# A change to a kernel

A Trainium2 kernel in Tile for eight cores. Each change is traced through the code before it is run; then its result is given, and at the end why.

## The inputs

From the reference program:

~~~python
kernel_name = 'mk_adj_resnorm_d2_adj_256_42c066'
~~~

The reference program's inputs, by name, type and shape, before any split over the cores:

~~~text
x: bfloat16 [16, 1024, 256]
adj: bfloat16 [16, 1024, 1024]
L0_gnn_W: bfloat16 [256, 256]
L0_gnn_a1: bfloat16 [256]
L0_gnn_a2: bfloat16 [256]
L0_gnn_g1: bfloat16 [1024]
L0_gnn_b1: bfloat16 [1024]
L0_gnn_g2: bfloat16 [1024]
L0_gnn_b2: bfloat16 [1024]
L0_gnn_g3: bfloat16 [256]
L0_gnn_b3: bfloat16 [256]
L1_gnn_W: bfloat16 [4, 256, 256]
L1_gnn_w1: bfloat16 [4, 256]
L1_gnn_b1: bfloat16 [4]
L1_gnn_w2: bfloat16 [4, 256]
L1_gnn_b2: bfloat16 [4]
L1_gnn_alpha: bfloat16 [4]
L1_gnn_bias: bfloat16 [4, 256]
~~~

## The kernel

This version passes the check below. Lines that stand in the diff are not repeated here, as marked.

~~~python
import concourse.bass as bass
import concourse.tile as tile
from concourse import mybir
from concourse.masks import make_identity
AF = mybir.ActivationFunctionType
OP = mybir.AluOpType
BF = mybir.dt.bfloat16
F32 = mybir.dt.float32
AX = mybir.AxisListType
N = 1024
NB = 2
NT = 8
F = 256
H = 4
EPS = 1e-5
def input_shard_spec():
    s = (("core_a", "core_b", "hbm"), None, None)
    return {"x": s, "adj": s}
def kernel(tc, ins, outs):
    nc = tc.nc
    GRP = [list(range(8))]
    x, adj, out = ins["x"], ins["adj"], outs[0]
    import contextlib
    with contextlib.ExitStack() as ctx:
        cst = ctx.enter_context(tc.sbuf_pool(name="cst", bufs=1))
# ... lines 26 to 33 stand in the diff
        xT = l0p.tile([128, 2, NB, N], BF, name="xT", tag="xT")
        aT = l0p.tile([128, 4], BF, name="aT")
        W0 = l0p.tile([128, 2, F], BF, name="W0")
        S.dma_start(out=W0[:], in_=ins["L0_gnn_W"].rearrange("(ob p) f -> p ob f", p=128))
        with nc.allow_non_contiguous_dma(reason="256-element vectors"):
            S.dma_start(out=aT[:, 0:2], in_=ins["L0_gnn_a1"].rearrange("(ob p) -> p ob", p=128))
            S.dma_start(out=aT[:, 2:4], in_=ins["L0_gnn_a2"].rearrange("(ob p) -> p ob", p=128))
        for b in range(NB):
            for kb in range(2):
                nc.sync.dma_start_transpose(out=xT[:, kb, b, :], in_=x[b, :, kb * 128 : (kb + 1) * 128])
        prm = l0p.tile([128, 128], BF, name="prm")
        V.memset(prm[:], 0.0)
        r0 = 0
        for nm in ("L0_gnn_g1", "L0_gnn_b1", "L0_gnn_g2", "L0_gnn_b2", "L0_gnn_g3", "L0_gnn_b3"):
            n = 8 if nm[-1] in "12" else 2
# ... lines 49 to 59 stand in the diff
                q.dma_start(out=W1[:, :, h, :], in_=ins["L1_gnn_W"][h].rearrange("(kb p) o -> p kb o", p=128))
            for k, nm in enumerate(("L1_gnn_w1", "L1_gnn_w2")):
# ... lines 62 to 68 stand in the diff
            for jb in range(NT):
                nc.sync.dma_start_transpose(out=adjT[:, b, jb, :], in_=adj[b, :, jb * 128 : (jb + 1) * 128])
        ident = cst.tile([128, 128], BF, name="ident")
# ... lines 72 to 78 stand in the diff
        V.memset(neg1[:], -1.0)
        identf = cst.tile([128, 128], F32, name="identf")
        V.tensor_copy(identf[:], ident[:])
        onesf = cst.tile([128, 128], F32, name="onesf")
        V.memset(onesf[:], 1.0)
        E3 = l0p.tile([128, NB * NT, 3], BF, name="E3")
        V.memset(E3[:, :, 0:1], 1.0)
        T3 = l0p.tile([128, NT, NB, 3], F32, name="T3")
        V.memset(T3[:, :, :, 0:1], float(N))
        def rsqrt(out_ap, in_ap, tmp):
            V.tensor_scalar(tmp, in_ap, EPS, None, ADD)
            G.tensor_tensor(out_ap, tmp, mhalf[:, 0 : in_ap.shape[-1]], OP.pow)
        def last(ap, n):
            if len(ap.shape) == 2:
                return ap.rearrange("p (t o) -> p t o", o=1).to_broadcast([ap.shape[0], ap.shape[1], n])
            return ap.rearrange("p t (b o) -> p t b o", o=1).to_broadcast([ap.shape[0], ap.shape[1], ap.shape[2], n])
        rc1 = l0p.tile([128, 8, 17], F32, name="rc1")
        rc2 = l0p.tile([128, 8, 16], F32, name="rc2")
        rc3 = l0p.tile([128, 8, 4], F32, name="rc3")
        man = contextlib.ExitStack()
        man.enter_context(tc.manual_schedule(engines={ET.PE, ET.Activation, ET.DVE, ET.Pool}))
        cur = []
        def ready(rc):
            cm = tc.collective(replica_groups=GRP, shared_outs=[rc], sems=1)
            cur.append((cm, cm.__enter__()))
        def exchange(rc, pay):
            cm, cc = cur.pop()
            cc.remote_dma_broadcast_einops(rc, pay, remote_sem=cc.sems[0], repeat="R p f -> S p R f")
            cc.wait_inc(cc.sems[0], 16, acquire=[rc])
            cm.__exit__(None, None, None)
        prmT = cst.tile([128, 36], F32, name="prmT")
        g1c, b1c, g2c, b2c = (prmT[:, 8 * k : 8 * k + 8] for k in range(4))
        g3c, b3c = prmT[:, 32:34], prmT[:, 34:36]
        v = l0p.tile([128, 2, 2], F32, name="v")
        vb = l0p.tile([128, 2, 128], BF, name="vb")
        v12 = l0p.tile([128, 2, 2], BF, name="v12")
        W0T = l0p.tile([128, 2, F], BF, name="W0T")
        Wh = l0p.tile([128, NB * NT, F], BF, name="Wh")
        eij = l0p.tile([128, NB * NT, 2], F32, name="eij")
        pe = tc.psum_pool(name="pe", bufs=1)
        pe_ctx = pe
        pe = pe_ctx.__enter__()
        ebc = pe.tile([128, NB, N], F32, name="ebc")
        ejp = pe.tile([128, NB * NT, 2], F32, name="ejp")
        vp = pe.tile([128, 2, 2], F32, name="vp", tag="m")
        for kb in range(2):
            for ob in range(2):
                T.matmul(vp[:, kb, :], W0[:, ob, kb * 128 : (kb + 1) * 128], aT[:, ob : 4 : 2], start=ob == 0, stop=ob == 1)
        V.tensor_copy(v[:], vp[:])
        for kb in range(2):
            V.tensor_scalar(vb[:, kb, :], ones[:], v[:, kb, 0:1], None, MUL)
        V.tensor_copy(v12[:], v[:])
        st = l0p.tile([128, NB, 2, 6], F32, name="st")
        mv = l0p.tile([128, NB, 2], F32, name="mv")
        esb = l0p.tile([128, NB, N], BF, name="esb")
        g = l0p.tile([128, NB, NT], F32, name="g")
        wtp = pe.tile([128, 2, F], BF, name="wtp", tag="tb0")
        for kb in range(2):
            for ob in range(2):
                T.transpose(wtp[:, kb, ob * 128 : (ob + 1) * 128], W0[:, ob, kb * 128 : (kb + 1) * 128], ident[:])
        S.copy(W0T[:], wtp[:])
        for b in range(NB):
            for ih in range(2):
                for kb in range(2):
                    T.matmul(ebc[:, b, ih * 512 : (ih + 1) * 512], vb[:, kb, :], xT[:, kb, b, ih * 512 : (ih + 1) * 512], start=kb == 0, stop=kb == 1)
                V.bn_stats(st[:, b, ih, :], ebc[:, b, ih * 512 : (ih + 1) * 512])
            for jb in range(NT):
                for kb in range(2):
                    T.matmul(ejp[:, b * NT + jb, :], xT[:, kb, b, jb * 128 : (jb + 1) * 128], v12[:, kb, :], start=b == 0 and jb == 0 and kb == 0, stop=kb == 1, skip_group_check=True)
            V.bn_aggr(mv[:, b, :], st[:, b])
            V.tensor_scalar(g[:, b, :], ejp[:, b * NT : (b + 1) * NT, 1], mv[:, b, 0:1], None, ADD)
        ready(rc1[:])
        pay1 = l0p.tile([128, 17], F32, name="pay1")
        g2s = l0p.tile([128, NB, NT], F32, name="g2s")
        V.tensor_tensor(pay1[:, 0:8], g[:, 0, :], g[:, 1, :], ADD)
        V.tensor_tensor(g2s[:], g[:], g[:], MUL)
        V.tensor_tensor(pay1[:, 16:17], mv[:, 0, 1:2], mv[:, 1, 1:2], ADD)
        V.tensor_tensor(pay1[:, 8:16], g2s[:, 0, :], g2s[:, 1, :], ADD)
        exchange(rc1[:], pay1[:])
        load_adj(0)
        late_loads()
        pt = pe.tile([128, 128], BF, name="pt", tag="m")
        T.transpose(pt[:], prm[:], ident[:])
        V.tensor_copy(prmT[:], pt[:, 0:36])
        V.tensor_copy(eij[:], ejp[:])
        ej = eij[:, :, 1].rearrange("p (b t) -> p t b", b=NB)
        S.copy(esb[:, 0, :], ebc[:, 0, :])
        V.tensor_copy(E3[:, :, 1:2], eij[:, :, 0:1])
        V.tensor_tensor(E3[:, :, 2:3], eij[:, :, 0:1], eij[:, :, 0:1], MUL)
        T2 = l0p.tile([128, NB, 2], F32, name="T2")
        V.tensor_scalar(T2[:, :, 0:1], mv[:, :, 0:1], float(N), None, MUL)
        for b in range(NB):
# ... lines 171 to 191 stand in the diff
        var1 = l0p.tile([128, 8], F32, name="var1")
        tmp8 = l0p.tile([128, 8], F32, name="tmp8")
        sj = l0p.tile([128, 8], F32, name="sj")
        cj = l0p.tile([128, NT, NB], F32, name="cj")
        V.tensor_tensor(tmp8[:], s1[:, 0:8], s1[:, 0:8], MUL)
        V.tensor_tensor(var1[:], s1[:, 8:16], tmp8[:], SUB)
        V.tensor_scalar(var1[:], var1[:], s1[:, 16:17], 0.0, ADD, MAX)
        rsqrt(sj[:], var1[:], tmp8[:])
        V.tensor_tensor(cj[:], ej, last(s1[:, 0:8], NB), SUB)
        V.tensor_tensor(sj[:], sj[:], g1c, MUL)
        V.tensor_tensor(cj[:], cj[:], last(sj[:], NB), MUL)
        ss = l0p.tile([128, 8], F32, name="ss")
        V.tensor_scalar(ss[:], sj[:], 0.0, 1e-30, OP.is_equal, MUL)
        V.tensor_tensor(cj[:], cj[:], last(b1c, NB), ADD)
        V.tensor_tensor(ss[:], ss[:], sj[:], ADD)
        rs = l0p.tile([128, 8], F32, name="rs")
        th = l0p.tile([128, NT, NB], F32, name="th")
        thb = l0p.tile([128, NT, NB], BF, name="thb")
        V.reciprocal(rs[:], ss[:])
        V.scalar_tensor_tensor(th[:], cj[:], -1.0, last(rs[:], NB), MUL, MUL)
        V.tensor_scalar(thb[:], th[:], 1e30, -1e30, MIN, MAX)
        tbs = []
        for b in range(NB):
            tbs.append(wk.tile([128, N], BF, name="tbs", tag="tbs"))
            for q in range(2):
                tb = pe.tile([128, 512], F32, name="tb", tag=f"tb{q}")
                for k in range(4):
                    jb = q * 4 + k
                    T.matmul(tb[:, k * 128 : (k + 1) * 128], thb[:, jb, b : b + 1].to_broadcast([128, 128]), ident[:], start=True, stop=True, skip_group_check=True)
                S.copy(tbs[b][:, q * 512 : (q + 1) * 512], tb[:])
        s2j = l0p.tile([128, 8], F32, name="s2j")
        c2 = l0p.tile([128, NT, NB], F32, name="c2")
        V.tensor_scalar(s2j[:], sj[:], 0.2, None, MUL)
        V.tensor_scalar(c2[:], cj[:], 0.2, None, MUL)
        L = big.tile([128, NB, NT, N], BF, name="L")
        zts, z1s = {}, {}
        def lz(k):
# ... lines 229 to 234 stand in the diff
        def lmax(k):
            b, jb = divmod(k, NT)
            V.tensor_tensor(L[:, b, jb, :], L[:, b, jb, :], zts[k][:], MAX)
        pos = l0p.tile([128, 3, 8], F32, name="pos")
        CL = l0p.tile([128, NT, NB, 2], F32, name="CL")
        CQ = l0p.tile([128, NT, NB, 3], F32, name="CQ")
        KT = l0p.tile([128, NT, NB, 3], F32, name="KT")
        K2 = l0p.tile([128, 2, NT], F32, name="K2")
        scj = l0p.tile([128, NT, NB], F32, name="scj")
        V.tensor_scalar(pos[:, 0, :], ss[:], 0.0, 2.0, OP.is_gt, MUL)
        V.tensor_scalar(pos[:, 1, :], pos[:, 0, :], -2.0, 5.0, MUL, ADD)
        V.tensor_scalar(pos[:, 2, :], pos[:, 0, :], -12.0, 25.0, MUL, ADD)
        V.tensor_scalar(pos[:, 0, :], pos[:, 0, :], -1.0, None, ADD)
        V.tensor_copy(CL[:, :, :, 0], cj[:])
        V.tensor_copy(CL[:, :, :, 1], last(sj[:], NB))
        V.tensor_tensor(scj[:], cj[:], last(sj[:], NB), MUL)
        V.tensor_tensor(CQ[:, :, :, 0], cj[:], cj[:], MUL)
        V.tensor_scalar(CQ[:, :, :, 1], scj[:], 2.0, None, MUL)
        V.tensor_tensor(CQ[:, :, :, 2], CL[:, :, :, 1], CL[:, :, :, 1], MUL)
        Sp = pe.tile([128, NT, NB, 3], F32, name="Sp", tag="m")
        npool = 0
        for b in range(NB):
            for ib in range(NT):
                t = b * NT + ib
                M = wk.tile([128, N], BF, name="M", tag="M", bufs=3)
                V.tensor_scalar(M[:], tbs[b][:], eij[:, t, 0:1], None, OP.is_lt)
                for jb in range(NT):
                    T.matmul(Sp[:, jb, b, :], M[:, jb * 128 : (jb + 1) * 128], E3[:, t, :], start=ib == 0 and jb == 0 and b == 0, stop=ib == NT - 1, skip_group_check=True)
                if b == 0 and ib == 0:
                    V.tensor_tensor(KT[:, :, :, 0:2], CL[:], T3[:, :, :, 0:2], MUL)
                    V.tensor_reduce(K2[:, 0, :], KT[:, :, :, 0:2], AX.XY, ADD)
                    V.tensor_tensor(K2[:, 0, :], K2[:, 0, :], pos[:, 1, :], MUL)
                    V.tensor_tensor(KT[:], CQ[:], T3[:], MUL)
                if b == 0 and ib == 1:
                    V.tensor_reduce(K2[:, 1, :], KT[:], AX.XY, ADD)
# ... lines 270 to 280 stand in the diff
        V.tensor_reduce(pay2[:, 0, :], CL[:], AX.XY, ADD)
        V.tensor_reduce(pay2[:, 1, :], CQ[:], AX.XY, ADD)
# ... lines 283 to 295 stand in the diff
        Dj = l0p.tile([128, NT], F32, name="Dj")
        t8b = l0p.tile([128, NT], F32, name="t8b")
        t8c = l0p.tile([128, NT], F32, name="t8c")
        V.tensor_scalar(s2[:, 0, :], s2[:, 0, :], 1.0 / (5 * 16 * N), None, MUL)
        V.tensor_tensor(t8b[:], s2[:, 0, :], s2[:, 0, :], MUL)
# ... lines 301 to 314 stand in the diff
        pay3 = l0p.tile([128, 4], F32, name="pay3")
        hbf = cst.tile([128, 3, H], F32, name="hbf")
# ... lines 317 to 326 stand in the diff
        nps = [pa.tile([128, 2, F], F32, name=f"n{k}") for k in range(7)]
        def sq(b, k):
            sl = slice(b * NT + 2 * k, b * NT + 2 * k + 2)
            if b == 0:
                G.tensor_tensor(h0s[:, sl, :], h0[:, sl, :], h0[:, sl, :], MUL)
            elif k % 2:
                S.activation(h0s[:, sl, :], h0[:, sl, :], AF.Square)
            else:
                V.tensor_tensor(h0s[:, sl, :], h0[:, sl, :], h0[:, sl, :], MUL)
        def evac(b, k, bank):
            sl = slice(b * NT + 2 * k, b * NT + 2 * k + 2)
            if b == 0 or k % 2 == 0:
                V.tensor_tensor(h0[:, sl, :], bank[:], last(rden0[:, sl], F), MUL)
            else:
                for q in range(2):
                    S.activation(h0[:, b * NT + 2 * k + q, :], bank[:, q, :], AF.Copy, scale=rden0[:, b * NT + 2 * k + q : b * NT + 2 * k + q + 1])
            sq(b, k)
        extra = []
        for kb in range(2):
            for q in range(2):
                for h in range(H):
                    extra.append((kb, q, h))
        scr = l0p.tile([128, F], BF, name="scr")
        def do_extra(n):
            for _ in range(n):
                if extra:
                    kb, q, h = extra.pop(0)
                    V.scalar_tensor_tensor(scr[:], W1[:, kb, h, :], 1.0, w12[:, q, h, :], MUL, MUL, accum_out=wf[:, kb, q, h : h + 1])
        V.tensor_copy(hbf[:], hb[:])
        V.tensor_scalar(oma[:], hbf[:, 0], -1.0, 1.0, MUL, ADD)
        V.tensor_tensor(b12[:, 0], hbf[:, 1], hbf[:, 2], ADD)
        for kb in range(2):
# ... lines 359 to 365 stand in the diff
                banks = nps[4:7] + [pa.tile([128, 2, F], F32, name="n0")]
            else:
                banks = nps[0:4]
# ... lines 369 to 380 stand in the diff
                for ib in range(NT):
                    T.matmul(banks[ib // 2][:, ib % 2, :], U[:, jb, ib * 128 : (ib + 1) * 128], Wh[:, b * NT + jb, :], start=jb == 0 and ib % 2 == 0, stop=jb == NT - 1, skip_group_check=True)
            if b == 1:
                ready(rc3[:])
            bsl = slice(b * NT, (b + 1) * NT)
            V.reciprocal(rden0[:, bsl], dps[:, bsl])
            for k in range(4):
                evac(b, k, banks[k])
        do_extra(16)
        sps = pa.tile([128, 4], F32, name="sps", tag="n1")
        for t in range(NB * NT):
            for q in range(4):
                src = (h0, h0s)[q // 2]
# ... lines 394 to 421 stand in the diff
        t4 = l0p.tile([128, 2], F32, name="t4")
        t4b = l0p.tile([128, 2], F32, name="t4b")
        scsh = l0p.tile([128, 4], F32, name="scsh")
        V.tensor_tensor(t4[:], s3[:, 0:2], s3[:, 0:2], MUL)
        V.tensor_tensor(t4[:], s3[:, 2:4], t4[:], SUB)
        V.tensor_scalar(t4[:], t4[:], 0.0, None, MAX)
        rsqrt(scsh[:, 0:2], t4[:], t4b[:])
# ... lines 429 to 439 stand in the diff
        lnmv = cst.tile([128, NB * NT, 2], F32, name="lnmv")
        rstd = cst.tile([128, NB * NT], F32, name="rstd")
        rtmp = cst.tile([128, NB * NT], F32, name="rtmp")
        us, as_, vs = {}, {}, {}
        def ln_a(grp):
            ts_ = slice(grp * 4, grp * 4 + 4)
            us[grp] = u = wk.tile([128, 4, F], BF, name="u0", tag="tbs")
            V.tensor_tensor(u[:], h0[:, ts_, :], bc3[:, 0:1, :].to_broadcast([128, 4, F]), MUL)
            V.tensor_tensor(u[:], u[:], bc3[:, 1:2, :].to_broadcast([128, 4, F]), ADD)
            as_[grp] = a = wk.tile([128, 4, F], BF, name="a0", tag="M", bufs=3)
            S.activation(a[:], u[:], AF.Exp, bias=neg1[:])
        def ln_b(grp):
            ts_ = slice(grp * 4, grp * 4 + 4)
            u, a = us[grp], as_[grp]
            V.tensor_scalar(a[:], a[:], 1.0, None, MIN)
            V.tensor_tensor(u[:], u[:], a[:], MAX)
            vs[grp] = vv = wk.tile([128, 4, F], BF, name="vv", tag="zt", bufs=3)
            V.tensor_tensor(vv[:], u[:], xn[:, ts_, :], ADD)
            for k in range(4):
                t = grp * 4 + k
                V.bn_stats(lnst[:, t, :], vv[:, k, :])
            for k in range(4):
                t = grp * 4 + k
                V.bn_aggr(lnmv[:, t, :], lnst[:, t, :])
            V.tensor_scalar(rtmp[:, ts_], lnmv[:, ts_, 1], EPS, None, ADD)
            G.tensor_tensor(rstd[:, ts_], rtmp[:, ts_], mhalf[:, 0:4], OP.pow)
        def ln_c(grp):
            vv = vs[grp]
# ... lines 468 to 524 stand in the diff
                fp = lp.tile([128, 2, F], F32, name="fp", tag="g")
                for kb in range(2):
                    T.matmul(fp[:].rearrange("p a b -> p (a b)"), x1T[:, kb, b, jb * 128 : (jb + 1) * 128], W1a[:, kb, hf * 2 : hf * 2 + 2, :].rearrange("p a b -> p (a b)"), start=kb == 0, stop=kb == 1)
# ... lines 528 to 534 stand in the diff
            for jb in range(NT):
                for ib in range(NT):
# ... lines 537 to 612 stand in the diff
                    V.tensor_tensor(ee[:], ee[:], u1[:], MAX)
# ... lines 614 to 620 stand in the diff
                        V.bn_stats(lnst[:, t, :], fv[:, k, :])
                        V.bn_aggr(lnmv[:, t, :], lnst[:, t, :])
                    V.tensor_scalar(rtmp[:, ts_], lnmv[:, ts_, 1], EPS, None, ADD)
                    G.tensor_tensor(rstd[:, ts_], rtmp[:, ts_], mhalf[:, 0:4], OP.pow)
                    for k in range(4):
                        t = b * NT + gq * 4 + k
                        V.tensor_scalar(outt[:, t, :], fv[:, k, :], lnmv[:, t, 0:1], rstd[:, t : t + 1], SUB, MUL)
        def send(b):
            with tc.collective(replica_groups=GRP, shared_outs=[rec[b]], sems=1) as cc:
                cc.remote_dma_broadcast_einops(rec[b], outt[:, b * NT : (b + 1) * NT, :].rearrange("p t f -> p (t f)"), remote_sem=cc.sems[0], repeat="R p f -> S R p f")
# ... lines 631 to 644 stand in the diff
        do_VW(0, 1)
        do_fts(0, 1)
        do_P(0, 2)
        do_B(0, 1)
        do_VW(0, 2)
        do_alpha(0, 3)
        do_P(0, 3)
        do_f2(1)
        do_alpha(1, 0)
        do_E(1)
        do_B(0, 2)
        do_VW(0, 3)
        do_fts(1, 0)
        do_VT(1)
        do_P(1, 0)
        do_B(0, 3)
        send(0)
        do_VW(1, 0)
        do_alpha(1, 1)
        do_P(1, 1)
        do_B(1, 0)
        do_VW(1, 1)
        do_fts(1, 1)
        do_alpha(1, 2)
        do_P(1, 2)
        do_B(1, 1)
        do_VW(1, 2)
        do_alpha(1, 3)
        do_P(1, 3)
        do_B(1, 2)
        do_VW(1, 3)
        do_B(1, 3)
        send(1)
~~~

## The check

Each version is built for the chip and then run in the instruction-level simulator with its race detector on. The run must end, and the outputs must be finite and agree with the reference within bounds. A version can fail by a data race, a semaphore race, a deadlock, NaN or inf, wrong values, a read of memory that it has not written, or a refusal by the build. The simulator fills memory that was never written with NaN and refuses most reads of bytes that still belong to an earlier tile. Tile gives a tile its slot at its first write; tiles of one tag take their slots in the order in which the code first writes them, while other ready work may be reordered; a deadlock over slots is found when the kernel is built. The race detector takes semaphore waits and drains, with what follows from them, as order. Queue order serves between TensorE's matmuls and transposes, except in the row-tile case below; on another engine it does not order a compute instruction's write after an earlier compute instruction's read, whatever the distance. It also counts as data races, when nothing orders them, two engines on one PSUM bank and 32-partition quadrant, reads included; two matmuls from different row tiles of one tiling mode into one bank and quadrant; and two Pool instructions in which different Q7 cores both read or both write the same 16 partitions, the cores being counted from each operand's start partition. A wait on an engine's compute instruction covers its earlier compute instructions. Most reads of SBUF or PSUM bytes last written under another tensor's name are refused, padding included.

## Change 1, to the kernel above

~~~diff
--- before.py
+++ after.py
@@ -26,8 +26,10 @@
         big = ctx.enter_context(tc.sbuf_pool(name="big", bufs=1))
         Pp = ctx.enter_context(tc.sbuf_pool(name="Pp", bufs=2))
         l0 = contextlib.ExitStack()
-        l0p = l0.enter_context(tc.sbuf_pool(name="l0p", bufs=1))
-        wk = l0.enter_context(tc.sbuf_pool(name="wk0", bufs=2))
+        l0p = l0.enter_context(tc.sbuf_pool(name="l0p", bufs=1, side="left"))
+        l0r = contextlib.ExitStack()
+        wk = l0r.enter_context(tc.sbuf_pool(name="wk0", bufs=2, side="right"))
+        l0b = l0r.enter_context(tc.sbuf_pool(name="l0b", bufs=1, side="right"))
         ET = mybir.EngineType
         V, G, S, T = nc.vector, nc.gpsimd, nc.scalar, nc.tensor
         MUL, ADD, SUB, MAX, MIN = OP.mult, OP.add, OP.subtract, OP.max, OP.min
@@ -49,11 +51,11 @@
             G.dma_start(out=prm[r0 : r0 + n, :], in_=ins[nm].rearrange("(r c) -> r c", c=128))
             r0 += n
         adjT = big.tile([128, NB, NT, N], BF, name="adjT")
-        xn = l0p.tile([128, NB * NT, F], BF, name="xn")
+        xn = l0b.tile([128, NB * NT, F], BF, name="xn")
         W1 = cst.tile([128, 2, H, F], BF, name="W1")
         w12 = l0p.tile([128, 2, H, F], BF, name="w12")
         hb = l0p.tile([128, 3, H], BF, name="hb")
-        brow = cst.tile([2, H, F], BF, name="brow")
+        bias = cst.tile([128, H, F], BF, name="bias")
         def late_loads():
             q = nc.sync
             for h in range(H):
@@ -62,7 +64,7 @@
                 q.dma_start(out=w12[:, k], in_=ins[nm].rearrange("h o -> (h o)").partition_broadcast(128).rearrange("p (h o) -> p h o", h=H))
             for k, nm in enumerate(("L1_gnn_alpha", "L1_gnn_b1", "L1_gnn_b2")):
                 q.dma_start(out=hb[:, k], in_=ins[nm][:].partition_broadcast(128))
-            q.dma_start(out=brow[1:2], in_=ins["L1_gnn_bias"].rearrange("(o h) f -> o h f", o=1))
+            q.dma_start(out=bias[:], in_=ins["L1_gnn_bias"].rearrange("h o -> (h o)").partition_broadcast(128).rearrange("p (h o) -> p h o", h=H))
             for b in range(NB):
                 q.dma_start(out=xn[:, b * NT : (b + 1) * NT, :], in_=x[b].rearrange("(t p) f -> p t f", p=128))
         def load_adj(b):
@@ -72,7 +74,6 @@
         make_identity(nc, ident[:])
         ones = cst.tile([128, 128], BF, name="ones")
         V.memset(ones[:], 1.0)
-        V.memset(brow[0:1], 1.0)
         mhalf = cst.tile([128, 16], F32, name="mhalf")
         V.memset(mhalf[:], -0.5)
         neg1 = cst.tile([128, 1], F32, name="neg1")
@@ -171,21 +172,15 @@
             V.scalar_tensor_tensor(T2[:, b, 1:2], mv[:, b, 0:1], mv[:, b, 0:1], mv[:, b, 1:2], MUL, ADD)
         V.tensor_scalar(T2[:, :, 1:2], T2[:, :, 1:2], float(N), None, MUL)
         V.tensor_copy(T3[:, :, :, 1:3], T2[:].rearrange("p (o b) c -> p o b c", o=1).to_broadcast([128, NT, NB, 2]))
-        def mk_Wh(t2, eng):
+        S.copy(esb[:, 1, :], ebc[:, 1, :])
+        for t2 in range(NT):
             wp = pe.tile([128, 2, F], F32, name="wp", tag=f"tb{t2 % 2}")
             for k in range(2):
                 t = t2 * 2 + k
                 b, jb = divmod(t, NT)
                 for kb in range(2):
                     T.matmul(wp[:, k, :], xT[:, kb, b, jb * 128 : (jb + 1) * 128], W0T[:, kb, :], start=k == 0 and kb == 0, stop=kb == 1, skip_group_check=True)
-            if eng is S:
-                S.copy(Wh[:, t2 * 2 : t2 * 2 + 2, :], wp[:])
-            else:
-                V.tensor_copy(Wh[:, t2 * 2 : t2 * 2 + 2, :], wp[:])
-        for t2 in range(NT):
-            mk_Wh(t2, S if t2 % 2 else V)
-            if t2 == 3:
-                S.copy(esb[:, 1, :], ebc[:, 1, :])
+            S.copy(Wh[:, t2 * 2 : t2 * 2 + 2, :], wp[:])
         s1 = l0p.tile([128, 17], F32, name="s1")
         V.tensor_reduce(s1[:], rc1[:].rearrange("p r f -> p f r"), AX.X, ADD)
         V.tensor_scalar(s1[:], s1[:], 1.0 / 16, None, MUL)
@@ -229,6 +224,10 @@
             b, jb = divmod(k, NT)
             zts[k] = wk.tile([128, N], BF, name="zt", tag="zt", bufs=3)
             S.activation(zts[k][:], esb[:, b, :], AF.Identity, bias=c2[:, jb, b : b + 1], scale=s2j[:, jb : jb + 1])
+        def lzp(k):
+            b, jb = divmod(k, NT)
+            zts[k] = wk.tile([128, N], BF, name="zt", tag="zt", bufs=3)
+            G.tensor_scalar(zts[k][:], L[:, b, jb, :], 0.2, 0.0, MUL, ADD)
         def lz1(k, eng):
             b, jb = divmod(k, NT)
             eng.tensor_scalar(L[:, b, jb, :], esb[:, b, :], sj[:, jb : jb + 1], cj[:, jb, b : b + 1], MUL, ADD)
@@ -270,11 +269,11 @@
                     V.tensor_tensor(K2[:, 1, :], K2[:, 1, :], pos[:, 2, :], MUL)
                     V.scalar_tensor_tensor(CL[:].rearrange("p t b c -> p t (b c)"), CL[:].rearrange("p t b c -> p t (b c)"), 4.0, last(pos[:, 0, :], 2 * NB), MUL, MUL)
                     V.scalar_tensor_tensor(CQ[:].rearrange("p t b c -> p t (b c)"), CQ[:].rearrange("p t b c -> p t (b c)"), 24.0, last(pos[:, 0, :], 3 * NB), MUL, MUL)
-        NPOOL = (0, 1, 2, 3, 4, 5, 6, 7, 8, 9)
-        NVEC = (10, 11, 12, 13, 14, 15)
-        for k in NPOOL[:7]:
+        for k in range(7):
             lz1(k, G)
         ready(rc2[:])
+        for k in range(10):
+            lz(k)
         pay2 = l0p.tile([128, 2, NT], F32, name="pay2")
         V.tensor_tensor(CL[:], CL[:], Sp[:, :, :, 0:2], MUL)
         V.tensor_tensor(CQ[:], CQ[:], Sp[:], MUL)
@@ -283,13 +282,12 @@
         V.tensor_tensor(pay2[:], pay2[:], K2[:], ADD)
         exchange(rc2[:], pay2[:].rearrange("p s t -> p (s t)"))
         load_adj(1)
-        for k in NPOOL[7:]:
+        for k in (7, 8, 9):
             lz1(k, G)
-        for k in range(8):
-            lz(k)
-            lmax(k)
-            if k >= 2:
-                lz1(NVEC[k - 2], V)
+        lmax(0)
+        lmax(1)
+        for k in (10, 11):
+            lz1(k, V)
         s2 = l0p.tile([128, 2, NT], F32, name="s2")
         V.tensor_reduce(s2[:].rearrange("p s t -> p (s t)"), rc2[:].rearrange("p r f -> p f r"), AX.X, ADD)
         Aj = l0p.tile([128, NT], F32, name="Aj")
@@ -301,14 +299,16 @@
         V.scalar_tensor_tensor(t8b[:], s2[:, 1, :], 1.0 / (25 * 16 * N), t8b[:], MUL, SUB)
         V.tensor_scalar(t8b[:], t8b[:], 0.0, None, MAX)
         rsqrt(Aj[:], t8b[:], t8c[:])
-        for k in (8, 9):
-            lz(k)
-            lmax(k)
+        lmax(2)
+        for k in (12, 13, 14, 15):
+            lz1(k, V)
+        for k in range(10, 16):
+            lzp(k)
         V.tensor_tensor(Aj[:], Aj[:], g2c, MUL)
         V.tensor_tensor(Dj[:], Aj[:], s2[:, 0, :], MUL)
         V.tensor_tensor(Dj[:], b2c, Dj[:], SUB)
         pe_ctx.__exit__(None, None, None)
-        h0 = l0p.tile([128, NB * NT, F], BF, name="h0")
+        h0 = l0b.tile([128, NB * NT, F], BF, name="h0")
         h0s = l0p.tile([128, NB * NT, F], BF, name="h0s", tag="xT")
         rden0 = l0p.tile([128, NB * NT], F32, name="rden0")
         emp = cst.tile([128, NB * NT], F32, name="emp")
@@ -317,10 +317,8 @@
         oma = cst.tile([128, H], F32, name="oma")
         b12 = cst.tile([128, 1, H], F32, name="b12")
         wf = l0p.tile([128, 2, 2, H], F32, name="wf")
-        wf1b = cst.tile([128, 2, H, 128], BF, name="wf1b")
-        wf2 = cst.tile([128, 2, H], BF, name="wf2")
+        wf12 = cst.tile([128, 2, 2, H], BF, name="wf12")
         W1a = cst.tile([128, 2, H, F], BF, name="W1a")
-        W1p = cst.tile([128, 2, H, F], BF, name="W1p")
         pa_ctx = tc.psum_pool(name="pa", bufs=1)
         pa = pa_ctx.__enter__()
         dps = pa.tile([128, NB * NT], F32, name="dps")
@@ -359,7 +357,7 @@
             for h in range(H):
                 G.tensor_scalar(W1a[:, kb, h, :], W1[:, kb, h, :], hbf[:, 0, h : h + 1], 0.0, MUL, ADD)
         bankmap = ([0, 1, 2, 3], [4, 5, 6, 0])
-        rest = list(range(10, 16))
+        rest = list(range(3, 16))
         for b in range(NB):
             U = Pp.tile([128, NT, N], BF, name="P")
             if b == 1:
@@ -369,12 +367,11 @@
             for jb in range(NT):
                 Y = L[:, b, jb, :]
                 S.activation(Y, Y, AF.Exp, bias=Dj[:, jb : jb + 1], scale=Aj[:, jb : jb + 1])
-                if rest:
-                    k = rest.pop(0)
-                    lz(k)
-                    lmax(k)
+                for _ in range(2):
+                    if rest:
+                        lmax(rest.pop(0))
                 V.tensor_tensor(U[:, jb, :], Y, adjT[:, b, jb, :], MUL)
-                if jb >= 2:
+                if b == 1:
                     do_extra(1)
                 for ib in range(NT):
                     T.matmul(dps[:, b * NT + ib : b * NT + ib + 1], Y[:, ib * 128 : (ib + 1) * 128], ones[:, 0:1], start=jb == 0 and ib == 0 and b == 0, stop=jb == NT - 1, skip_group_check=True)
@@ -394,28 +391,12 @@
                 T.matmul(sps[:, q : q + 1], src[:, t, (q % 2) * 128 : (q % 2 + 1) * 128], ones[:, 0:1], start=t == 0 and q == 0, stop=t == NB * NT - 1, skip_group_check=True)
         V.tensor_copy(pay3[:], sps[:])
         exchange(rc3[:], pay3[:])
-        for b in range(NB):
-            for jb in range(4 if b == 0 else 0):
-                S.activation(L[:, b, jb, :], adjT[:, b, jb, :], AF.Exp)
         dgp = pa.tile([128, NB * NT], F32, name="dgp", tag="n2")
         for t in range(NB * NT):
             b, ib = divmod(t, NT)
             for jb in range(NT):
                 T.matmul(dgp[:, t : t + 1], adjT[:, b, jb, ib * 128 : (ib + 1) * 128], ones[:, 0:1], start=t == 0 and jb == 0, stop=jb == NT - 1, skip_group_check=True)
-        for kb in range(2):
-            for h in range(H):
-                V.tensor_scalar(wf1b[:, kb, h, :], ones[:], wf[:, kb, 0, h : h + 1], None, MUL)
-                G.tensor_scalar(W1p[:, kb, h, :], W1[:, kb, h, :], oma[:, h : h + 1], 0.0, MUL, ADD)
-            V.tensor_copy(wf2[:, kb, :], wf[:, kb, 1, :])
-        emp3 = cst.tile([128, NB * NT, 3], BF, name="emp3")
-        V.memset(emp3[:], 1.0)
-        V.tensor_scalar(emp3[:, :, 2], dgp[:], 0.0, None, OP.is_equal)
-        emT = cst.tile([3, NB * NT, 128], BF, name="emT")
-        for q in range(4):
-            ep = pa.tile([3, 512], F32, name="ep", tag=f"n{3 + q % 2}")
-            for k in range(4):
-                T.matmul(ep[:, k * 128 : (k + 1) * 128], emp3[:, q * 4 + k, :], ident[:], start=True, stop=True, skip_group_check=True)
-            V.tensor_copy(emT[:, q * 4 : q * 4 + 4, :].rearrange("p t c -> p (t c)"), ep[:])
+        V.tensor_copy(wf12[:], wf[:])
         s3 = l0p.tile([128, 4], F32, name="s3")
         V.tensor_reduce(s3[:], rc3[:].rearrange("p r f -> p f r"), AX.X, ADD)
         V.tensor_scalar(s3[:], s3[:], 1.0 / (16 * N), None, MUL)
@@ -429,11 +410,18 @@
         V.tensor_tensor(scsh[:, 0:2], scsh[:, 0:2], g3c, MUL)
         V.tensor_tensor(t4[:], scsh[:, 0:2], s3[:, 0:2], MUL)
         V.scalar_tensor_tensor(scsh[:, 2:4], b3c, 1.0, t4[:], ADD, SUB)
-        bc3 = l0p.tile([128, 2, F], BF, name="bc3")
+        bc3 = l0b.tile([128, 2, F], BF, name="bc3")
         bp = pa.tile([128, 512], F32, name="bp", tag="n5")
         for q in range(4):
             T.matmul(bp[:, q * 128 : (q + 1) * 128], scsh[:, q : q + 1].to_broadcast([128, 128]), identf[:], start=True, stop=True, skip_group_check=True)
         S.copy(bc3[:].rearrange("p s f -> p (s f)"), bp[:])
+        V.tensor_scalar(emp[:], dgp[:], 0.0, None, OP.is_equal)
+        pa_ctx.__exit__(None, None, None)
+        man.close()
+        l0.close()
+        l1a = ctx.enter_context(tc.sbuf_pool(name="l1a", bufs=1, side="left"))
+        lp = ctx.enter_context(tc.psum_pool(name="lp", bufs=4))
+        lpn = ctx.enter_context(tc.psum_pool(name="lpn", bufs=2))
         x1 = big.tile([128, NB * NT, F], BF, name="x1")
         x1T = big.tile([128, 2, NB, N], BF, name="x1T")
         lnst = cst.tile([128, NB * NT, 6], F32, name="lnst")
@@ -468,57 +456,43 @@
             for k in range(4):
                 t = grp * 4 + k
                 V.tensor_scalar(x1[:, t, :], vv[:, k, :], lnmv[:, t, 0:1], rstd[:, t : t + 1], SUB, MUL)
-            tp = pa.tile([128, 2, 512], BF, name="tp", tag=f"n{grp % 2}")
+            tp = lp.tile([128, 2, 512], BF, name="tp", tag="g")
             for k in range(4):
                 t = grp * 4 + k
                 for kb in range(2):
                     T.transpose(tp[:, kb, k * 128 : (k + 1) * 128], x1[:, t, kb * 128 : (kb + 1) * 128], ident[:])
             b, ih = divmod(grp, 2)
             S.copy(x1T[:, :, b, ih * 512 : (ih + 1) * 512], tp[:])
-        ln_a(0)
-        ln_a(1)
-        ln_b(0)
-        ln_b(1)
-        ln_c(0)
-        ln_a(2)
-        ln_c(1)
-        ln_a(3)
-        ln_b(2)
-        ln_b(3)
-        ln_c(2)
-        ln_c(3)
-        pa_ctx.__exit__(None, None, None)
-        man.close()
-        l0.close()
-        wk = ctx.enter_context(tc.sbuf_pool(name="wk1", bufs=2))
-        l1p = ctx.enter_context(tc.sbuf_pool(name="l1p", bufs=1))
-        rec = nc.dram_tensor("rec", [NB, 8, 128, NT * F], BF)
-        lp = ctx.enter_context(tc.psum_pool(name="lp", bufs=3))
-        lpn = ctx.enter_context(tc.psum_pool(name="lpn", bufs=5))
         r12 = cst.tile([128, NB * NT, 2, H], F32, name="r12")
         rdE = cst.tile([128, NB * NT], F32, name="rdE")
+        cE = cst.tile([128, H, NB * NT], F32, name="cE")
         outt = x1
-        fx, al, VW, R3, VT = {}, {}, {}, {}, {}
+        rec = nc.dram_tensor("rec", [NB, 8, 128, NT * F], BF)
+        ald = nc.dram_tensor("ald", [NB, H, N], BF)
+        fx, al, VW, VT = {}, {}, {}, {}
         def do_f2(b):
             f2p = lp.tile([128, NT, H], F32, name="f2p", tag="g")
             for jb in range(NT):
                 for kb in range(2):
-                    T.matmul(f2p[:, jb, :], x1T[:, kb, b, jb * 128 : (jb + 1) * 128], wf2[:, kb, :], start=kb == 0 and jb == 0, stop=kb == 1, skip_group_check=True)
-            f2b = wk.tile([128, NT, H], F32, name="f2b")
+                    T.matmul(f2p[:, jb, :], x1T[:, kb, b, jb * 128 : (jb + 1) * 128], wf12[:, kb, 1, :], start=kb == 0 and jb == 0, stop=kb == 1, skip_group_check=True)
+            f2b = l1a.tile([128, NT, H], F32, name="f2b")
             V.tensor_tensor(f2b[:], f2p[:], b12[:].to_broadcast([128, NT, H]), ADD)
             for q, sc in ((0, 1.0), (1, -0.8)):
                 S.activation(r12[:, b * NT : (b + 1) * NT, q, :], f2b[:], AF.Exp, scale=sc)
+            a4 = l1a.tile([H, N], BF, name="a4")
+            for ih in range(2):
+                fa = lp.tile([H, 512], F32, name="fa", tag="g")
+                for kb in range(2):
+                    T.matmul(fa[:], wf12[:, kb, 0, :], x1T[:, kb, b, ih * 512 : (ih + 1) * 512], start=kb == 0, stop=kb == 1)
+                S.activation(a4[:, ih * 512 : (ih + 1) * 512], fa[:], AF.Exp, scale=0.8)
+            nc.sync.dma_start(out=ald[b], in_=a4[:])
         def do_alpha(b, h):
-            al[b, h] = l1p.tile([128, N], BF, name="al", bufs=3)
-            for ih in range(2):
-                fa = lp.tile([128, 512], F32, name="fa", tag="g")
-                for kb in range(2):
-                    T.matmul(fa[:], wf1b[:, kb, h, :], x1T[:, kb, b, ih * 512 : (ih + 1) * 512], start=kb == 0, stop=kb == 1)
-                S.activation(al[b, h][:, ih * 512 : (ih + 1) * 512], fa[:], AF.Exp, scale=0.8)
+            al[b, h] = l1a.tile([128, N], BF, name="al", bufs=3)
+            nc.sync.dma_start(out=al[b, h][:], in_=ald[b, h].partition_broadcast(128))
         def do_fts(b, hf):
             hs = (hf * 2, hf * 2 + 1)
             for h in hs:
-                fx[b, h] = l1p.tile([128, NT, 257], BF, name="fx", bufs=4)
+                fx[b, h] = l1a.tile([128, NT, 257], BF, name="fx", bufs=4)
                 G.tensor_copy(fx[b, h][:, :, 256], r12[:, b * NT : (b + 1) * NT, 0, h])
             for jb in range(NT):
                 t = b * NT + jb
@@ -528,7 +502,7 @@
                 for k, h in enumerate(hs):
                     S.activation(fx[b, h][:, jb, 0:256], fp[:, k, :], AF.Copy, scale=r12[:, t, 0, h : h + 1])
         def do_E(b):
-            for jb in range(4 if b == 0 else 0, NT):
+            for jb in range(NT):
                 S.activation(L[:, b, jb, :], adjT[:, b, jb, :], AF.Exp)
         def do_VT(b):
             dE = lp.tile([128, NT], F32, name="dE", tag="g")
@@ -537,76 +511,71 @@
                     T.matmul(dE[:, ib : ib + 1], L[:, b, jb, ib * 128 : (ib + 1) * 128], ones[:, 0:1], start=jb == 0 and ib == 0, stop=jb == NT - 1, skip_group_check=True)
             bsl = slice(b * NT, (b + 1) * NT)
             V.reciprocal(rdE[:, bsl], dE[:])
-            rdb = wk.tile([128, N], F32, name="rdb", bufs=1)
-            for ih in range(2):
-                rp = lp.tile([128, 512], F32, name="rp", tag="g")
-                for k in range(4):
-                    t = b * NT + ih * 4 + k
-                    T.matmul(rp[:, k * 128 : (k + 1) * 128], rdE[:, t : t + 1].to_broadcast([128, 128]), identf[:], start=True, stop=True, skip_group_check=True)
-                S.copy(rdb[:, ih * 512 : (ih + 1) * 512], rp[:])
-            VT[b] = l1p.tile([128, 2, N], BF, name="VT", bufs=2)
+            for h in range(H):
+                V.tensor_scalar(cE[:, h, bsl], emp[:, bsl], hbf[:, 0, h : h + 1], oma[:, h : h + 1], MUL, ADD)
+                V.tensor_tensor(cE[:, h, bsl], cE[:, h, bsl], rdE[:, bsl], MUL)
+            VT[b] = l1a.tile([128, 2, N], BF, name="VT", bufs=2)
             for ih in range(2):
                 for fb in range(2):
                     vp_ = lp.tile([128, 512], F32, name="vp_", tag="g")
                     for jb in range(NT):
                         T.matmul(vp_[:], x1[:, b * NT + jb, fb * 128 : (fb + 1) * 128], L[:, b, jb, ih * 512 : (ih + 1) * 512], start=jb == 0, stop=jb == NT - 1)
-                    V.tensor_tensor(VT[b][:, fb, ih * 512 : (ih + 1) * 512], vp_[:], rdb[:, ih * 512 : (ih + 1) * 512], MUL)
-            cs = lp.tile([128, 2], F32, name="cs", tag="g")
-            for jb in range(NT):
-                for fb in range(2):
-                    T.matmul(cs[:, fb : fb + 1], x1[:, b * NT + jb, fb * 128 : (fb + 1) * 128], ones[:, 0:1], start=jb == 0 and fb == 0, stop=jb == NT - 1, skip_group_check=True)
-            cs3 = wk.tile([128, 2, 3], BF, name="cs3")
-            V.memset(cs3[:], 0.0)
-            V.tensor_scalar(cs3[:, :, 2], cs[:], 1.0 / N, None, MUL)
-            R3[b] = l1p.tile([3, H, F], BF, name="R3", bufs=2)
-            for hf in range(2):
-                rp3 = lp.tile([3, 512], F32, name="rp3", tag="g")
-                hsl = slice(hf * 2, hf * 2 + 2)
-                T.matmul(rp3[:], ident[0:2, 0:3], brow[:, hsl, :].rearrange("p h f -> p (h f)"), start=True, stop=False)
-                for kb in range(2):
-                    T.matmul(rp3[:], cs3[:, kb, :], W1a[:, kb, hsl, :].rearrange("p h f -> p (h f)"), start=False, stop=kb == 1)
-                V.tensor_copy(R3[b][:, hsl, :].rearrange("p h f -> p (h f)"), rp3[:])
+                    if fb:
+                        V.tensor_copy(VT[b][:, fb, ih * 512 : (ih + 1) * 512], vp_[:])
+                    else:
+                        S.copy(VT[b][:, fb, ih * 512 : (ih + 1) * 512], vp_[:])
         def do_VW(b, h):
-            VW[b, h] = l1p.tile([128, NT, F], BF, name="VW", bufs=3)
+            VW[b, h] = l1b.tile([128, NT, F], BF, name="VW", bufs=2)
+            xb = l1b.tile([128, NT, F], BF, name="xb", bufs=1)
+            G.tensor_tensor(xb[:], x1[:, b * NT : (b + 1) * NT, :], bias[:, h : h + 1, :].to_broadcast([128, NT, F]), ADD)
             for i2 in range(NT // 2):
                 fp = lp.tile([128, 2, F], F32, name="fp", tag="g")
                 for k in range(2):
                     ib = i2 * 2 + k
                     for kb in range(2):
-                        T.matmul(fp[:, k, :], VT[b][:, kb, ib * 128 : (ib + 1) * 128], W1p[:, kb, h, :], start=k == 0 and kb == 0, stop=False, skip_group_check=True)
-                    T.matmul(fp[:, k, :], emT[:, b * NT + ib, :], R3[b][:, h, :], start=False, stop=True, skip_group_check=True)
-                S.copy(VW[b, h][:, i2 * 2 : i2 * 2 + 2, :], fp[:])
-            G.tensor_tensor(VW[b, h][:], VW[b, h][:], x1[:, b * NT : (b + 1) * NT, :], ADD)
+                        T.matmul(fp[:, k, :], VT[b][:, kb, ib * 128 : (ib + 1) * 128], W1[:, kb, h, :], start=k == 0 and kb == 0, stop=kb == 1, skip_group_check=True)
+                    S.activation(VW[b, h][:, ib, :], fp[:, k, :], AF.Copy, scale=cE[:, h, b * NT + ib : b * NT + ib + 1])
+                if i2 % 2:
+                    sl = slice(i2 * 2 - 2, i2 * 2 + 2)
+                    G.tensor_tensor(VW[b, h][:, sl, :], VW[b, h][:, sl, :], xb[:, sl, :], ADD)
         Pt = {}
         def do_P(b, h):
             P = Pp.tile([128, NT, N], BF, name="P")
             Pt[b, h] = P
-            for jb in (6, 7, 0, 1, 2, 3, 4, 5):
+            for jb in (7, 0, 1, 2, 3, 4, 5, 6):
                 t = b * NT + jb
                 V.tensor_scalar(P[:, jb, :], al[b, h][:], r12[:, t, 1, h : h + 1], None, MAX)
-                eng = G if jb >= 6 else V
+                eng = G if jb >= 7 else V
                 eng.tensor_tensor(P[:, jb, :], P[:, jb, :], adjT[:, b, jb, :], MUL)
         accs = {}
         def do_B(b, h):
             P = Pt[b, h]
             if h == 0:
-                accs[b] = l1p.tile([128, NT, F], BF, name="acc", bufs=1)
+                accs[b] = l1b.tile([128, NT, F], BF, name="acc", bufs=1)
             acc = accs[b]
             for gq in range(2):
-                u1 = wk.tile([128, 4, F], BF, name="u1", bufs=3)
-                for k in range(4):
-                    ib = gq * 4 + k
-                    np_ = lpn.tile([128, 512], F32, name="np_")
-                    rdn = wk.tile([128, 1], F32, name="rdn", bufs=8)
-                    for jb in range(NT):
-                        T.matmul(np_[:, 0:257], P[:, jb, ib * 128 : (ib + 1) * 128], fx[b, h][:, jb, :], start=jb == 0, stop=jb == NT - 1)
-                    V.tensor_scalar(rdn[:], np_[:, 256:257], 1e-30, None, MAX)
+                u1 = l1b.tile([128, 4, F], BF, name="u1", bufs=3)
+                for ig in range(2):
+                    np_ = lpn.tile([128, 2, 512], F32, name="np_")
+                    rdn = cst.tile([128, 2], F32, name="rdn", bufs=4)
+                    ib0 = gq * 4 + ig * 2
+                    for k in range(2):
+                        for jb in range(NT):
+                            T.matmul(np_[:, k, 0:257], P[:, jb, (ib0 + k) * 128 : (ib0 + k + 1) * 128], fx[b, h][:, jb, :], start=jb == 0, stop=jb == NT - 1)
+                    V.tensor_scalar(rdn[:], np_[:, :, 256], 1e-30, None, MAX)
                     V.reciprocal(rdn[:], rdn[:])
-                    V.scalar_tensor_tensor(u1[:, k, :], np_[:, 0:256], rdn[:], VW[b, h][:, ib, :], MUL, ADD)
+                    us_ = u1[:, ig * 2 : ig * 2 + 2, :]
+                    if ig == 0:
+                        for k in range(2):
+                            V.scalar_tensor_tensor(u1[:, k, :], np_[:, k, 0:256], rdn[:, k : k + 1], VW[b, h][:, ib0 + k, :], MUL, ADD)
+                    else:
+                        for k in range(2):
+                            S.activation(u1[:, 2 + k, :], np_[:, k, 0:256], AF.Copy, scale=rdn[:, k : k + 1])
+                        V.tensor_tensor(us_, us_, VW[b, h][:, ib0 : ib0 + 2, :], ADD)
                 isl = slice(gq * 4, gq * 4 + 4)
-                ee = wk.tile([128, 4, F], BF, name="ee", bufs=3)
-                S.activation(ee[:], u1[:], AF.Exp, bias=neg1[:])
-                V.tensor_scalar(ee[:], ee[:], 1.0, None, MIN)
+                ee = l1b.tile([128, 4, F], BF, name="ee", bufs=3)
+                S.activation(ee[:], u1[:], AF.Exp)
+                V.tensor_scalar(ee[:], ee[:], 1.0, -1.0, MIN, ADD)
                 if h == 0:
                     V.tensor_tensor(acc[:, isl, :], ee[:], u1[:], MAX)
                 else:
@@ -614,7 +583,7 @@
                     (V if h == H - 1 else G).tensor_tensor(acc[:, isl, :], acc[:, isl, :], ee[:], ADD)
                 if h == H - 1:
                     ts_ = slice(b * NT + gq * 4, b * NT + gq * 4 + 4)
-                    fv = wk.tile([128, 4, F], F32, name="fv", bufs=1)
+                    fv = l1b.tile([128, 4, F], F32, name="fv", bufs=1)
                     V.scalar_tensor_tensor(fv[:], acc[:, isl, :], 1.0 / H, x1[:, ts_, :], MUL, ADD)
                     for k in range(4):
                         t = b * NT + gq * 4 + k
@@ -631,14 +600,28 @@
                 cc.wait_inc(cc.sems[0], 16, acquire=[rec[b]])
             for r in range(8):
                 (nc.sync if r % 2 else nc.scalar).dma_start(out=out[r * 2 + b].rearrange("(t p) f -> p t f", p=128), in_=rec[b, r].rearrange("p (t f) -> p t f", f=F))
+        ln_a(0)
+        ln_a(1)
+        ln_b(0)
+        ln_b(1)
+        ln_c(0)
+        ln_c(1)
         do_f2(0)
         do_alpha(0, 0)
+        do_alpha(0, 1)
+        do_E(0)
+        ln_a(2)
+        ln_a(3)
+        ln_b(2)
+        ln_b(3)
+        ln_c(2)
+        ln_c(3)
         do_P(0, 0)
         do_fts(0, 0)
-        do_alpha(0, 1)
-        do_E(0)
+        l0r.close()
+        l1b = ctx.enter_context(tc.sbuf_pool(name="l1b", bufs=1, side="right"))
+        do_VT(0)
         do_P(0, 1)
-        do_VT(0)
         do_VW(0, 0)
         do_B(0, 0)
         do_alpha(0, 2)
~~~

### Trace

1. Hunks in order.
 - Pools: `l0p` on the left; `wk0` and a new `l0b` on the right, under `l0r`.
 - `xn` moves to `l0b`; `brow` becomes `bias` [128,4,256], loaded by broadcast.
 - `mk_Wh` becomes an inline loop with all copies on ScalarE, and `esb[:, 1]` is copied before it.
 - `lzp` is added: Pool writes a tile of tag `zt`.
 - `lz(0..9)` are issued together after `ready(rc2[:])`; `lmax(0..2)` come later; `lzp(10..15)` follow; `rest` is 3..15, two per `jb`.
 - `wf12` replaces `wf1b` and `wf2`; `W1p`, `emp3` and `emT` go; `emp` is written from `dgp`.
 - `pa`, `man` and `l0` close before the layer norm; `lp` has 4 slots, `lpn` 2 slots of two banks.
 - alpha goes through DRAM `ald`; `cE` scales VW; `xb` carries x1 plus bias.
 - `do_B` takes pairs, with ELU in plain form; the call order is new.

2. PSUM. `lp` tiles hold at most 2048 bytes: `tp` is 2·512·2, `fp` is 2·256·4. Four slots use 4 banks. `np_` is [128,2,512] F32, 4096 bytes or two banks, times 2 slots: 4 banks. The total is 8 of 8. Each matmul output, `np_[:, k, 0:257]`, stays in one bank. `dgp` and `bp` are read (`emp`, `bc3`) before `pa_ctx.__exit__`. This closes.

3. Lifetimes after `l0.close()`. The layer norm reads `h0`, `bc3` and `xn` in `l0b`, tags `tbs`, `M` and `zt` in `wk0`, and `neg1` and `mhalf` in `cst`. The right side closes only after `ln_c(3)`. `hbf`, `oma`, `b12`, `emp`, `wf12` and `W1a` are in `cst`. `wf12` is copied from `wf` before `l0p` closes. No reader of a closed pool is found.

4. Values. Is the ELU changed? Formerly u carried +1 from `brow[0:1]`, giving elu+1. Now exp(u), `MIN` 1, `ADD` −1, then max with u gives elu. The average over heads shifts by 1, and the layer norm removes a common shift. For an empty row, `cE` = (alpha + 1 − alpha)·rdE, and exp(0)=1 makes VT/dE the mean of x1, as the removed `cs`/N term did. Otherwise `cE` = (1−alpha)·rdE, the old `W1p` factor times the old `rdb`. `lzp` forms 0.2·L, equal to 0.2·sj·e + 0.2·cj. The values agree.

5. alpha. `a4` [4,1024] is written by ScalarE in both halves, stored to `ald[b]`, then read as `ald[b, h].partition_broadcast(128)`. `do_f2(0)` follows `ln_c(0)` and `ln_c(1)`, which write both halves of `x1T` for b=0. `do_f2(1)` follows `ln_c(3)`. The load is after its store in code, on one named tensor; Tile orders dependent accesses with semaphores. Every byte has a writer.

6. Slots in layer 1. `al` has 3: `al(0,3)` needs `do_P(0,0)` finished, which is earlier; `al(1,0)` needs `do_P(0,1)`, earlier. `fx` has 4: `do_fts(1,0)` needs B(0,0) and B(0,1), earlier; `do_fts(1,1)` needs B(0,3), earlier. `VW` has 2: each VW(b,h) comes after the B of the one before it. `Pp` has 2: `do_P(0,2)` follows B(0,0), `do_P(1,0)` follows B(0,2). `acc` has 1: B(1,0) follows B(0,3). These close.

7. New operands. Pool's new operands are all in SBUF: `x1`, `bias`, `xb`, `VW`, `L`, `zts`. `np_` and `fp` are read by VectorE and ScalarE. `V.tensor_scalar(rdn[:], np_[:, :, 256], ...)` has one PSUM input; `V.scalar_tensor_tensor` takes `np_` from PSUM and `VW` from SBUF. The Trainium skill allows VectorE one tensor input from PSUM, so this is legal.

8. Tag `zt` in layer 0. It has `bufs=3` in `lz`, `lzp` and `vv`. The write order is zt0..zt9 by ScalarE, then zt10..zt15 by Pool. Each tile's last reader is `lmax(k)` on VectorE, so the write of zt(k) needs lmax(k−3).
 - lz(0), lz(1), lz(2) take the three slots.
 - lz(3) needs lmax(0), lz(4) lmax(1), lz(5) lmax(2).
 - lz(6) needs lmax(3), lz(7) lmax(4), lz(8) lmax(5), lz(9) lmax(6).
 Is each of those lmax reachable while ScalarE is stopped?

9. The span lies inside `tc.manual_schedule(engines={ET.PE, ET.Activation, ET.DVE, ET.Pool})`, whose name and engine list indicate code order on those queues. ScalarE and VectorE are strict FIFO by the Trainium skill's page on TensorE.
 - ScalarE from `ready(rc2[:])`: lz(0) … lz(9), then `S.activation(Y, Y, AF.Exp, ...)` for b=0, jb=0. No ScalarE operation in the printed code lies between.
 - VectorE: the pay2 work, lmax(0), lmax(1), lz1(10), lz1(11), the s2 work, lmax(2), lz1(12..15), Aj and Dj, hbf and its kin, then the loop.
 - Up to there VectorE needs Pool's `pow` and the exchange, none of which needs ScalarE past lz(2). Thus lz(3), lz(4), lz(5) run.

10. Loop b=0, jb=0. `rest` starts at 3, so VectorE issues lmax(3) and lmax(4). zt3 and zt4 exist, so both finish, freeing slots for lz(6) and lz(7). Next on VectorE: `V.tensor_tensor(U[:, jb, :], Y, adjT[:, b, jb, :], MUL)`. It reads Y after the Exp. That Exp stands on ScalarE behind lz(8) and lz(9). lz(8) needs lmax(5), which VectorE issues at jb=1, behind this product. The ring is: product waits Exp, Exp waits lz(8), lz(8) waits lmax(5), lmax(5) waits the product.

11. Could Pool or a larger tag break the ring? The printed uses of `zt` all have `bufs=3`. lzp(10) comes after zt9 in tag order and frees nothing. In the earlier version each `lz(k)` was followed by its `lmax(k)`, including those with `rest`, so no Exp stood behind a third unread tile. Only moving the Exp ahead of lz(8) would break it; its inputs L[0,0], Aj and Dj are ready, so free reordering could do that. Code order under the manual schedule does not.

12. Space. Tiles in `big` and `Pp` are unchanged. `l0b` plus `wk0` come to about 33 KiB on the right and `l1b` to about 32 KiB, with `l1a` about 33 KiB on the left replacing `l0p`; the sum stays near 190 KiB, under the 208 KiB limit.

13. Weighing. Values, banks, lifetimes and the layer 1 slots hold. The slot ring at zt8 is met in layer 0 and is certain if the four engines keep code order. The doubt is only how freely work inside the manual schedule may move. The forecast is a deadlock over the three `zt` slots, found at the build.

Verdict before the run: it deadlocks (chance of passing: 27 in 100).

### Result

The version deadlocked.

~~~text
concourse.bass_interp.DeadlockException: Deadlock detected!
Tile zt_598 (needed by I-599, InstActivation from kernel.py::226) is waiting for a slot of tag 'zt' (without tag= or offset=, a tile's tag is its name) of pool 'wk0' (bufs=3); all of that tag's slots are held by zt_592, zt_594, zt_596.
If the tiles on a line above must be live at the same time, raise bufs= for their tag or give some of them another tag.
Core 0, ins I-601, InstActivation from kernel.py::226 deadlocked waiting for instruction I-599, InstActivation from kernel.py::226 to start in instruction I-601
Core 0, ins I-643, InstTensorScalarPtr from kernel.py::230 deadlocked waiting for instruction I-601, InstActivation from kernel.py::226 to start in instruction I-643
Core 0, ins I-645, InstTensorScalarPtr from kernel.py::230 deadlocked waiting for instruction I-643, InstTensorScalarPtr from kernel.py::230 to start in instruction I-645
Core 0, ins I-647, InstTensorScalarPtr from kernel.py::230 deadlocked waiting for instruction I-645, InstTensorScalarPtr from kernel.py::230 to start in instruction I-647
Core 0, ins I-684, InstTensorScalarPtr from kernel.py::358 deadlocked waiting for instruction I-653, InstTensorScalarPtr from kernel.py::230 to start in instruction I-684
Core 0, ins I-685, InstTensorScalarPtr from kernel.py::358 deadlocked waiting for instruction I-684, InstTensorScalarPtr from kernel.py::358 to start in instruction I-685
Core 0, ins I-686, InstTensorScalarPtr from concourse/kerne
~~~

## Why change 1 failed

Another version passed the same check. Against the failing version:

~~~diff
--- before.py
+++ after.py
@@ -219,10 +219,11 @@
         V.tensor_scalar(s2j[:], sj[:], 0.2, None, MUL)
         V.tensor_scalar(c2[:], cj[:], 0.2, None, MUL)
         L = big.tile([128, NB, NT, N], BF, name="L")
-        zts, z1s = {}, {}
+        zts = {}
+        zz = Pp.tile([128, NT, N], BF, name="P")
         def lz(k):
             b, jb = divmod(k, NT)
-            zts[k] = wk.tile([128, N], BF, name="zt", tag="zt", bufs=3)
+            zts[k] = zz[:, k, :] if k < 8 else wk.tile([128, N], BF, name="zt", tag="zt", bufs=3)
             S.activation(zts[k][:], esb[:, b, :], AF.Identity, bias=c2[:, jb, b : b + 1], scale=s2j[:, jb : jb + 1])
         def lzp(k):
             b, jb = divmod(k, NT)
~~~

Under `tc.manual_schedule` the engines keep code order, and tag `zt` has `bufs=3`. The change issues `lz(0)` to `lz(9)` together, before their `lmax`, so ScalarE's `lz(8)` needs the slot that `lmax(5)` frees.

Only `lmax(0)` to `lmax(2)` stand before the loop. At b=0, jb=0 `rest` gives `lmax(3)` and `lmax(4)`. VectorE then meets `V.tensor_tensor(U[:, jb, :], Y, adjT[:, b, jb, :], MUL)`, which needs the `Exp` of `Y`. That `Exp` is queued behind `lz(8)` and `lz(9)`, and `lmax(5)` is behind the product: a ring.

The ids fit. Six `lzp` calls from I-643 end at I-653. Line 226 of the failing version is the write in `lz` and line 230 the write in `lzp`. I-643, the first `lzp`, waits for I-601, so by the order of the tag I-601 is `lz(9)` and I-599 is `lz(8)`, with zt_592, zt_594 and zt_596 the tiles of k=5, 6, 7. The printed part names neither the `Exp` nor `lmax(5)`; that half comes from the code. The deciding rule, a tile waiting for a slot of its tag, is in the message.

Earlier, each `lz(k)` was followed by its `lmax(k)`.

The repair's `zz[:, k, :] if k < 8` gives eight tiles their own bytes. `lz(8)`, `lz(9)` and `lzp(10)` then fill the three slots, no ScalarE instruction waits for one, and `lmax(8)` comes at jb=2. That cures it.

On a chip. The build stops while the instructions are being ordered, so no program exists and nothing reaches a chip.

The trace in hindsight. Steps 8 to 10 decided it: `zt` order, the position of the `Exp`, and the two `lmax` per `jb`. They predicted the stop at `lz(8)` with k=5, 6, 7 held, which fits the message.

Step 11 is false in "Only moving the Exp ahead of lz(8) would break it": issuing `lmax(5)` and `lmax(6)` before the jb=0 product would break it too, since zt5 and zt6 free slots for `lz(8)` and `lz(9)`.

Step 9 guessed code order from the name of `manual_schedule`; the wait of I-601 for I-599 does not show it, because the order of first writes within the tag explains that wait, as it does the wait of I-643 on Pool for I-601 on ScalarE. The wait of I-684 for I-653 does show it for Pool, since I-684 writes `W1a` and touches no `zt` tile. For ScalarE it follows from the stop itself: the `Exp` had its inputs, so a free order would have run it. That settles the doubt left in step 13. Step 12 puts `l1a` at about 33 KiB; its tiles come to 32,960 bytes, about 32 KiB, which does not change the conclusion. The other numbers recount: 8 banks, 33 KiB for `l0b` plus `wk0`, 32 KiB for `l1b`.

To carry over. When a change issues producers of a small tag in a batch ahead of their consumers on another engine kept in code order, take each producer that lacks a free slot, not only the first, and check whether the consumer that frees its slot waits for anything queued behind that producer.
